# A change to a kernel

A Trainium2 kernel in raw Bass. Each change is traced through the code before it is run; then its result is given, and at the end why.

## The inputs

From the reference program:

~~~python
kernel_name = 'mk_metaformer_d1_conv_nchw384_r2_755444'
~~~

The reference program's inputs, by name, type and shape:

~~~text
x: float32 [16, 192, 32, 32]
L0_conv_weight: float32 [192, 1, 7, 7]
L0_ffn_W1: float32 [768, 192]
L0_ffn_b1: float32 [768]
L0_ffn_W2: float32 [192, 768]
L0_ffn_b2: float32 [192]
~~~

## The kernel

This version passes the check below. Parts that the changes do not touch are left out, as marked.

~~~python
import concourse.bass as bass
from concourse import mybir
from contextlib import ExitStack
F32 = mybir.dt.float32
F16 = mybir.dt.float16
ALU = mybir.AluOpType
ACT = mybir.ActivationFunctionType
AX = mybir.AxisListType
RMAX = bass.bass_isa.ReduceOp.max
P = 128
B, C, H, W = 16, 192, 32, 32
PIX = H * W
HID = 4 * C
KS, PAD = 7, 3
GROUPS = 5
C1 = C - P
HALF = PIX // 2
QTR = HALF // 2
RB = 4
NB = H // RB
NN = B * NB
PAIRS = B // 2
SG = 16
NSG = C // SG
BLK = NN * SG
CG, CU = 4, 2
NCG, NCU = C // CG, C // CU
UW = 64
WW = 3 * CU * P
XSC = 16.0
QB, QEPS = 128.0, 1e-5
CLIP = 127.99999237060547
MT = HID // P
MH = MT // 2
RP1 = HID // GROUPS // 3
RP2 = C // GROUPS
FT = (B // GROUPS * GROUPS) * 2
GT = FT // GROUPS
OW = HALF + QTR
WTN = (3 * HID + MT * C) // 2
PREP = 14
ARENA = 52544
YR, Y2R = 9, 8
YC = 3
KEPT = 4
LAGA = GT
LAGH = LAGA + 1
LAG2 = LAGH + 1
LAGE = LAG2 + 1
LAGF = LAGE + GT
MH = MT // 2
VBLK = {k: (0, 1, 2, 3, 8, 9, 10) if k < PAIRS - 2 else tuple(range(9)) for k in range(PAIRS)}
BATCH = ((0, 2), (2, 6), (6, 10), (10, 12), (12, 15))
BSTEP = (-2, -1, 0, 1, 2)
FREED = {3: 2, 4: 3, 5: 3, 6: 4, 7: 5, 8: 5}
FIRST = 12
BUFS = [u % 4 if u < FIRST else (4, 5, 0, 1, 2, 3)[(u - FIRST) % 6] for u in range(NCU)]
def build(nc, x, cw, w1, b1, w2, b2, out):
    ctx = ExitStack()
    with ctx:
        arena = ctx.enter_context(nc.sbuf_tensor("arena", [P, ARENA], F32))
        def view(at, words, dt=F32):
            v = arena[:, at:at + words]
            return v if dt == F32 else v.bitcast(dt)
        def sb(name, shape, dt=F32):
            return ctx.enter_context(nc.sbuf_tensor(name, shape, dt))
        def sem(name):
            return ctx.enter_context(nc.semaphore(name))
        kz_d = nc.dram_tensor("kz_d", (RB, NCU, 3 * CU * UW * RB), F32).ap()
        park_d = nc.dram_tensor("park_d", (2 * (B - KEPT), P, RB * C), F32).ap()
        X1 = view(0, NN * C).rearrange("p (n c) -> p n c", n=NN)
        XB = NN * C
        XN = view(XB, C * NN).rearrange("p (c n) -> p c n", c=C)
        R = XB + C * NN
        PW = 3 * PIX
        nat = [view(at, PW).rearrange("p (s n) -> p s n", s=3) for at in (XB - 2 * NB * C, R)]
        KZ = view(5 * 2 * NB * C, 6144)[0:C // 2].rearrange("p (r d s u t) -> p r d s u t", r=RB, d=3, s=2, u=UW)
        wb_at = [R + i * WW for i in range(4)] + [XB, XB + WW]
        WB = [view(at, WW).rearrange("p (d c m) -> p d c m", d=3, c=CU) for at in wb_at]
        at = XB + 2 * WW
        WT = view(at, WTN)
        W1A, W1M, W1Q = [WT[:, i * HID // 2:(i + 1) * HID // 2].bitcast(F16) for i in range(3)]
        W2T = WT[:, 3 * HID // 2:WTN].bitcast(F16).rearrange("p (m c) -> p m c", m=MT)
        at += WTN
        w1w = view(at, GROUPS * 3 * C).rearrange("p (g n) -> p g n", g=GROUPS)
        at += GROUPS * 3 * C
# ... lines 87 to 90 left out
        TT = view(XB, 2 * 3 * HALF // 2, F16).rearrange("p (r k n) -> p r k n", r=2, k=3)
        assert 3 * HALF <= 2 * WW
        at = XB + 2 * WW + WTN
        TN = view(at, 2 * RB * C).rearrange("p (r j c) -> p r j c", r=2, j=RB)
        at += 2 * RB * C
        Y2 = view(at, Y2R * OW).rearrange("p (r n) -> p r n", r=Y2R)
# ... lines 97 to 99 left out
        XL = [view(at + i * C * RB, C * RB).rearrange("p (n c) -> p n c", n=RB) for i in range(3)]
        at += 3 * C * RB
        XF = [view(at + i * C * RB, C * RB).rearrange("p (n c) -> p n c", n=RB) for i in range(2)]
        at += 2 * C * RB
        HI = view(at, MT * HALF, F16).rearrange("p (r m n) -> p r m n", r=2, m=MT)
        SA = view(at, NN * 6).rearrange("p (n k) -> p n k", n=NN)
        assert at >= XB + 7 * BLK and at + NN * 6 <= XB + 8 * BLK
        at += MT * HALF
        YB = at
        at = ARENA - 2 * P - P // 2
        assert YB + YC * MT * HALF <= at and R + PW <= at and R + 4 * WW <= at
        perm, ones, ident = view(at, P), view(at + P, P), view(at + 2 * P, P // 2, F16)
        KK = 2 * KS * KS
# ... lines 113 to 116 left out
        b2s = sb("b2s", [P, 2])
        eps = sb("eps", [P, 2])
        ST = sb("ST", [P, 2 * NB, 6])
        DF = sb("DF", [P, 2 * NB])
        SM = sb("SM", [P, NN])
        VR = sb("VR", [P, NN])
# ... lines 123 to 126 left out
        gm = sb("gm", [P, 10])
        bank = [ctx.enter_context(nc.psum_tensor(f"bank{i}", [P, 512], F32)) for i in range(8)]
# ... lines 129 to 131 left out
        t2 = [bank[2 + m // 3][:, (m % 3) * 96:(m % 3) * 96 + 95].bitcast(F16).rearrange("p (g q) -> p g q", g=GROUPS)
              for m in range(MT)]
        m1p = bank[0:2]
        m2a, m2b = bank[2], bank[3]
        tA, tB = bank[4], bank[5]
        xA, xB = bank[6], bank[7]
        consts = sem("consts"); zeroed = sem("zeroed"); ld_k = sem("ld_k"); ker_step = sem("ker_step")
        st_ker = sem("st_ker")
        ld_x = [sem(f"ld_x{i}") for i in range(2)]
        tr1 = sem("tr1"); ev_x = sem("ev_x")
# ... lines 142 to 144 left out
        ld_wb = [sem(f"ld_wb{i}") for i in range(6)]
# ... lines 146 to 150 left out
        tnv = sem("tnv"); trP = sem("trP"); trQ = sem("trQ"); thi = sem("thi"); tlo = sem("tlo")
        mm1 = sem("mm1"); ev1 = sem("ev1"); amx = sem("amx")
        gmx = sem("gmx"); gall = sem("gall"); gsc_t = sem("gsc_t"); gsc = sem("gsc")
        gelu = sem("gelu"); hiA = sem("hiA"); hiV = sem("hiV"); lo2 = sem("lo2")
        mm2 = [sem("mm2a"), sem("mm2b")]; ev2 = sem("ev2"); amx2 = sem("amx2")
        gmx2 = sem("gmx2"); gall2 = sem("gall2"); gsc2_t = sem("gsc2_t"); gsc2 = sem("gsc2")
        xps = sem("xps"); clipd = sem("clipd"); fin = sem("fin"); f15 = sem("f15")
        st_o = [sem(f"st_o{i}") for i in range(Y2R)]; st_f15 = sem("st_f15")
        block = ctx.enter_context(nc.Block())
        def x1half(h, parked):
            return X1[:, RB * h:RB * h + RB, :] if parked is None or h < 2 * KEPT else parked
        def by_rows(o):
            return o.rearrange("p (r w) -> p w r", r=RB)[:, ::-1, :]
        def yslot(u):
            r = u % YR
            at = YB + r * MT * HALF if r < YC else KEPT * NB * C + (r - YC) * MT * HALF
            return view(at, MT * HALF).rearrange("p (g n) -> p g n", n=QTR)
        def low_half(u, m0, m1):
            y = yslot(u)[:, 2 * m0:2 * m1, :].bitcast(F16)
            return y.rearrange("p g (n e) -> p g n e", e=2)[:, :, :, 0]
        def hib(u, m0, m1):
            return HI[:, u % 2, m0:m1, :].rearrange("p m (h n) -> p (m h) n", n=QTR)
        def conv_out_parts(g):
            return X1[:, :, g * CG:(g + 1) * CG], cps[g % 4][:, :].rearrange("p (c n) -> p n c", c=CG)
        def uses(u):
            return BUFS[:u + 1].count(BUFS[u])
        def user_before(u):
            return max((k for k in range(u) if BUFS[k] == BUFS[u]), default=-1)
        def mean1(k):
            return SM[:, 2 * NB * (k % 3):2 * NB * (k % 3 + 1)]
        def var1(k):
            return VR[:, 2 * NB * (k % 3):2 * NB * (k % 3 + 1)]
        def kz_rows(r):
            return [(max(0, r + 1 - RB * d), min(RB, r + 1 + KS - RB * d)) for d in range(3)]
        KZ_USED = [(1 if r == RB - 1 else 0, 2 if r == 0 else 3) for r in range(RB)]
        KER_STEPS = 7 + 2 * sum(z > a for r in range(RB) for a, z in kz_rows(r)) + 1
        def batch_of(i):
            return next(k for k, (a, z) in enumerate(BATCH) if a <= i < z)
        def taken(i):
            return batch_of(i) + 1
        @block.sync
        def _(sp):
            sp.dma_start(kraw, cw.rearrange("(p s) o a b -> p (s o) a b", s=2)).then_inc(ld_k, 16)
            def load_x(k):
                t = nat[k % 2]
                sp.dma_start(t[:, 0:2, :], x[2 * k:2 * k + 2, 0:P, :].rearrange("b c n -> c b n")).then_inc(ld_x[k % 2], 16)
                for e in range(2):
                    sp.dma_start(t[e * C1:(e + 1) * C1, 2, :], x[2 * k + e, P:C, :]).then_inc(ld_x[k % 2], 16)
            load_x(0)
            load_x(1)
            for k in range(2, PAIRS):
                sp.wait_ge(tr1, NB * (k - 1))
                load_x(k)
                if k == 3:
                    sp.wait_ge(ker_step, KER_STEPS)
                    for r, (d0, d1) in enumerate(KZ_USED):
                        sp.dma_start(kz_d[r, :, d0 * CU * UW * RB:d1 * CU * UW * RB],
                                     KZ[:, r, d0:d1, :, :, :].rearrange("p d s u t -> p (d s u t)")).then_inc(st_ker, 16)
            def load_bands(u):
                for r in range(RB):
                    d0, d1 = KZ_USED[r]
                    win = CU * UW * RB
                    src = bass.AP(kz_d.tensor, ((r * NCU + u) * 3 + d0) * win,
                                  [[RB, W], [UW * RB, CU * (d1 - d0)], [1, P]])
                    dst = WB[BUFS[u]][r * W:(r + 1) * W, d0:d1, :, :].rearrange("p d c m -> p (d c) m")
                    sp.dma_start(dst, src).then_inc(ld_wb[BUFS[u]], 16)
            sp.wait_ge(st_ker, 16 * RB)
            sp.wait_ge(tr1, NB * PAIRS)
            for u in range(NCU):
                if u >= 4:
                    sp.wait_ge(conv, 8 if BUFS[u] >= 4 and user_before(u) < 0 else user_before(u) + 1)
                load_bands(u)
            for e in range(2):
                sp.wait_ge(cev[e], NCG // 2)
            for k in range(KEPT // 2, PAIRS):
                a = 4 * (k - KEPT // 2)
                sp.dma_start(park_d[a:a + 4].rearrange("h p m -> p h m"), X1[:, 2 * NB * k:2 * NB * (k + 1), :]
                             .rearrange("p (h n) c -> p h (n c)", h=4)).then_inc(st_pk[k], 16)
            def bring_on(h):
                sp.dma_start(XL[h % 3].rearrange("p n c -> p (n c)"), park_d[h - 2 * KEPT]).then_inc(ld_l[h % 3], 16)
            def bring_back(h):
                sp.dma_start(XF[h % 2].rearrange("p n c -> p (n c)"), park_d[h - 2 * KEPT]).then_inc(ld_f[h % 2], 16)
            def store(u, slot, done):
                b, half = u // 2, u % 2
                sp.dma_start(out[b, 0:P, half * HALF:(half + 1) * HALF], Y2[:, slot, 0:HALF]).then_inc(done, 16)
                for e in range(2):
                    at = half * HALF + e * QTR
                    sp.dma_start(out[b, P:C, at:at + QTR], Y2[e * C1:(e + 1) * C1, slot, HALF:OW]).then_inc(done, 16)
# ... lines 239 to 263 left out
        def _(pool):
            def diagonal(m):
                pool.affine_select(out=m, in_=m, compare_op=ALU.not_equal, fill=1.0, base=0,
                                   pattern=[[-1, P]], channel_multiplier=1).then_inc(consts, 1)
            pool.memset(identf[:, :], 0.0).then_inc(consts, 1)
            pool.wait_ge(consts, 1)
            diagonal(identf[:, :])
            pool.memset(eps[:, 0:1], 1e-6).then_inc(consts, 1)
            pool.memset(eps[:, 1:2], 1e-5 / (XSC * XSC)).then_inc(consts, 1)
            pool.memset(view(5 * 2 * NB * C, 6144), 0.0).then_inc(zeroed, 1)
            pool.memset(ident, 0.0).then_inc(consts, 1)
            pool.wait_ge(consts, 5)
            diagonal(ident)
            pool.memset(ones, 1.0).then_inc(consts, 1)
            pool.tensor_scalar(perm.rearrange("p (w r) -> p r w", r=RB)[:, :, ::-1],
                               identf[:, :].rearrange("p (r w) -> p r w", r=RB), 1.0, None, ALU.mult).then_inc(consts, 1)
            def blanks(at, n, before):
                bufs = view(at, n * WW).rearrange("p (b d m) -> p b d m", b=n, d=3)
                pool.memset(bufs[0:W, :, 2, :], 0.0).then_inc(blank, 1)
                pool.wait_ge(blank, before + 1)
                pool.memset(bufs[P - W:P, :, 0, :], 0.0).then_inc(blank, 1)
            pool.wait_ge(tr1, NB * PAIRS)
            pool.wait_ge(consts, 8)
            blanks(R, 4, 0)
            pool.wait_ge(conv, 8)
            pool.wait_ge(blank, 2)
            blanks(XB, 2, 2)
            pool.wait_ge(blank, 4)
            for s in range(FT + LAGF):
                if 1 <= s <= FT and s % GT == 0:
                    g = s // GT - 1
                    pool.wait_ge(gmx, g + 1)
                    pool.partition_all_reduce(gm[:, 1:2], gm[:, 0:1], P, RMAX).then_inc(gall, 1)
                u = s - LAGH
                if 0 <= u < FT:
                    for e, done in enumerate((hiA, hiV)):
                        pool.wait_ge(done, u + 1)
                        pool.tensor_tensor(out=low_half(u, e * MH, (e + 1) * MH), in0=yslot(u)[:, e * MT:(e + 1) * MT, :],
                                           in1=hib(u, e * MH, (e + 1) * MH), op=ALU.subtract).then_inc(lo2, 1)
                u = s - LAGE
                if 0 <= u < FT and u % GT == GT - 1:
                    pool.wait_ge(gmx2, u // GT + 1)
                    pool.partition_all_reduce(gm[:, 7:8], gm[:, 6:7], P, RMAX).then_inc(gall2, 1)
        @block.scalar
        def _(act):
            act.dma_start(b1s[:, :], b1.rearrange("(m p) -> p m", p=P), allow_slow_non_contiguous=True).then_inc(ld_b, 16)
            act.dma_start(b2s[:, 0:1], b2[0:P].rearrange("(p o) -> p o", o=1)).then_inc(ld_b, 16)
            for e in range(2):
                act.dma_start(b2s[e * C1:(e + 1) * C1, 1:2], b2[P:C].rearrange("(p o) -> p o", o=1)).then_inc(ld_b, 16)
            act.wait_ge(consts, 4)
            def bring(k):
# ... lines 315 to 326 left out
            def deviation(k):
                act.wait_ge(var, k + 1)
                v = var1(k)
                act.activation(v, v, ACT.Sqrt, bias=eps[:, 0:1], scale=1.0 / C).then_inc(sd, 1)
            def normal1(k):
                act.wait_ge(nm, k + 1)
                for n in range(2 * NB):
                    if n not in VBLK[k]:
                        b = 2 * NB * k + n
                        last = act.activation(XN[:, :, b], X1[:, b, :], ACT.Identity, bias=mean1(k)[:, n:n + 1],
                                              scale=var1(k)[:, n:n + 1])
                last.then_inc(xnA, 1)
# ... lines 339 to 345 left out
            def conv_out(g):
                act.wait_ge(conv, 2 * (g + 1))
                dst, src = conv_out_parts(g)
                act.activation(dst, src, ACT.Copy).then_inc(cev[0], 1)
            def sign(dst, src, mean):
                act.activation(dst, src, ACT.Sign, bias=mean, scale=1.0).then_inc(prep_sign, 1)
            for g in range(0, NCG, 2):
                conv_out(g)
                if g == 24:
                    for q in range(GROUPS):
                        act.dma_start(w1w[0:RP1, q, :], w1[q * 3 * RP1:(q + 1) * 3 * RP1, :]
                                      .rearrange("(p r) c -> p (r c)", r=3)).then_inc(ld_w, 16)
                        act.dma_start(w2w[0:RP2, q, :], w2[q * RP2:(q + 1) * RP2, :]).then_inc(ld_w, 16)
                if g == 38:
                    act.wait_ge(prep_mean, 2)
# ... lines 361 to 366 left out
            def x_alone(h):
                act.wait_ge(xps, h + 1)
                act.activation(Y2[:, Y2R - 2 + h, 0:HALF], xA[:, :], ACT.Copy).then_inc(f15, 1)
                act.activation(Y2[:, Y2R - 2 + h, HALF:OW], xB[:, 0:QTR], ACT.Copy).then_inc(f15, 1)
            def deviation2(k):
                a, z = BATCH[k]
                cols = slice(a * NB, z * NB)
                act.wait_ge(var, PAIRS + k + 1)
                act.activation(VR[:, cols], VR[:, cols], ACT.Sqrt, bias=eps[:, 1:2],
                               scale=1.0 / (C * XSC * XSC)).then_inc(sd, 1)
            def token_high(h):
                if h >= 2:
                    act.wait_ge(mm1, MT * (h - 1))
                act.wait_ge(trP, h + 1)
                act.activation(TT[:, h % 2, 0, :], tA[:, :], ACT.Copy).then_inc(thi, 1)
                act.wait_ge(trQ, h + 1)
                act.activation(TT[:, h % 2, 1, :], tB[:, :], ACT.Copy).then_inc(thi, 1)
            def hidden(s, m):
                c = s * MT + m
                act.wait_ge(mm1, c + 1)
                if m == 0:
                    if s >= YR:
                        act.wait_ge(mm2[1], s - YR + 1)
                    elif s >= YC:
                        act.wait_ge(st_pk[KEPT // 2 + s - YC], 16)
                        act.wait_ge(f15, 4)
                        act.wait_ge(var, PAIRS + FREED[s])
                act.activation(yslot(s)[:, 2 * m:2 * m + 2, :], m1p[c % 2][:, :].rearrange("p (h n) -> p h n", h=2),
                               ACT.Identity, bias=b1s[:, m:m + 1], scale=1.0).then_inc(ev1, 1)
            def gelus(u, part):
                act.wait_ge(gsc, u // GT + 1)
                y = yslot(u)[:, 4 * part:4 * part + 4, :]
                act.activation(y, y, ACT.Gelu, scale=gm[:, 5:6]).then_inc(gelu, 1)
            def high(u):
                act.wait_ge(gelu, 3 * (u + 1))
                if u >= 2:
                    act.wait_ge(mm2[1], u - 1)
                act.activation(hib(u, 0, MH), yslot(u)[:, 0:MT, :], ACT.Copy).then_inc(hiA, 1)
            def result(u):
                if u >= Y2R:
                    act.wait_ge(st_o[u % Y2R], 48 * (u // Y2R))
                elif u >= Y2R - 2:
                    act.wait_ge(st_f15, 48 * (u - Y2R + 3))
                act.wait_ge(mm2[0], u + 1)
                act.activation(Y2[:, u % Y2R, 0:HALF], m2a[:, :], ACT.Identity, bias=b2s[:, 0:1], scale=1.0).then_inc(ev2, 1)
                act.wait_ge(mm2[1], u + 1)
                act.activation(Y2[:, u % Y2R, HALF:OW], m2b[:, 0:QTR], ACT.Identity, bias=b2s[:, 1:2], scale=1.0).then_inc(ev2, 1)
            for s in range(-2, FT + LAGF):
                if s == -2:
                    x_alone(0)
                    x_alone(1)
                if s == -2:
                    deviation2(0)
                u, first = s - LAGA, (s - LAGA) % GT == 0
                if 0 <= s - LAGH < FT:
                    high(s - LAGH)
                if 0 <= s - LAGE < FT:
                    result(s - LAGE)
                for m in range(MT):
                    if 0 <= s < FT:
                        hidden(s, m)
                    if m == 1 and 0 <= s + 1 < FT:
                        token_high(s + 1)
                    if m % 2 and 0 <= u < FT and not first:
                        gelus(u, m // 2)
                    for k in range(1, len(BATCH)):
                        if BSTEP[k] + 1 == s and m == 3:
                            deviation2(k)
                if 0 <= u < FT and first:
                    for part in range(3):
                        gelus(u, part)
        @block.vector
        def _(dve):
            v = nc.vector
            dve.wait_ge(ld_k, 16)
            rev = slice(None, None, -1)
            def rot(s, k):
                w = kraw[:, s, :, :]
                if k == 1:
                    return w[:, :, rev].rearrange("p a b -> p b a")
                if k == 2:
                    return w[:, rev, rev]
                return w[:, rev, :].rearrange("p a b -> p b a")
# ... lines 450 to 467 left out
            MIX = 15
            def have(kk):
                k = max(0, kk - PAIRS)
                return min(kk, PAIRS) * 2 * NB + sum(q - p for p, q in BATCH[:k]) * NB
# ... lines 472 to 481 left out
            def stats1(k):
                dve.wait_ge(ev_x, NB * (k + 1))
                if k >= 3:
                    dve.wait_ge(xnA, k - 2)
                    dve.wait_ge(xnV, k - 2)
                for n in range(2 * NB):
                    v.bn_stats(ST[:, n, :], X1[:, 2 * NB * k + n, :]).then_inc(bn, 1)
                merge(k, ST[:, 0:2 * NB, :], DF[:, 0:2 * NB], mean1(k), var1(k))
# ... lines 490 to 505 left out
            def weight_sums():
                dve.wait_ge(ld_w, 32 * GROUPS)
                v.reduce_sum(wsum[0:RP1, 0:GROUPS], w1w[0:RP1, :, :], axis=AX.X).then_inc(prep_sum, 1)
                v.reduce_sum(wsum[0:RP2, GROUPS:], w2w[0:RP2, :, :], axis=AX.X).then_inc(prep_sum, 1)
# ... lines 510 to 517 left out
            def weight_copies(part):
                dve.wait_ge(prep_t, part + 1)
                n = GROUPS * 3 * RP1
                if part == 0:
                    for dst in (W1A, W1M, W1Q):
                        v.memset(dst[:, n:], 0.0).then_inc(prep_done, 1)
                    for dst, src, ch in ((W1A, t1a, slice(0, P)), (W1Q, t1b, slice(0, P)), (W1M, t1a, slice(0, C1)),
                                         (W1M, t1b, slice(C1, P))):
                        o = dst[ch, 0:n].rearrange("p (g q r) -> p g r q", g=GROUPS, r=3)
                        i = src[ch, :].rearrange("p (g r q) -> p g r q", g=GROUPS, r=3)[:, :, :, 0:RP1]
                        v.tensor_copy(o, i).then_inc(prep_done, 1)
                else:
                    v.memset(W2T[:, :, GROUPS * RP2:], 0.0).then_inc(prep_done, 1)
                    for m in range(MT):
                        v.tensor_copy(W2T[:, m, 0:GROUPS * RP2].rearrange("p (g q) -> p g q", g=GROUPS),
                                      t2[m]).then_inc(prep_done, 1)
            def lower_statistics(a, z):
                for n in range(a, z):
                    v.bn_stats(SA[:, n, :], X1[:, n, 0:P]).then_inc(bnA, 1)
            per = NN // 8
            for g in range(NCG):
                if g % 2:
                    dve.wait_ge(conv, 2 * (g + 1))
                    dst, src = conv_out_parts(g)
                    v.tensor_copy(dst, src).then_inc(cev[1], 1)
                if g == 32:
                    for e in range(2):
# ... lines 545 to 590 left out
            def scales(k):
                a, z = BATCH[k]
                cols = slice(a * NB, z * NB)
                dve.wait_ge(sd, PAIRS + k + 1)
                v.reciprocal(VR[:, cols], VR[:, cols]).then_inc(rs, 1)
                dve.wait_ge(rs, PAIRS + k + 1)
                v.tensor_tensor(out=SM[:, cols], in0=SM[:, cols], in1=VR[:, cols], op=ALU.mult).then_inc(nm, 1)
            def normal(h):
                i, half = h // 2, h % 2
                dve.wait_ge(nm, PAIRS + taken(i))
                if i >= KEPT:
                    dve.wait_ge(ld_l[h % 3], 16 * ((h - 2 * KEPT) // 3 + 1))
                if h >= 2:
                    dve.wait_ge(trQ, h - 1)
                x1 = x1half(h, XL[h % 3])
                for jj in range(RB):
                    n = RB * h + jj
                    last = v.tensor_scalar(TN[:, h % 2, jj, :], x1[:, jj, :], VR[:, n:n + 1], SM[:, n:n + 1], ALU.mult, ALU.add)
                last.then_inc(tnv, 1)
            def token_low(h):
                t = TT[:, h % 2, :, :]
                dve.wait_ge(thi, 2 * h + 2)
                v.tensor_tensor(out=t[:, 2, :], in0=tB[:, :], in1=t[:, 1, :], op=ALU.subtract).then_inc(tlo, 1)
                dve.wait_ge(tlo, 2 * h + 1)
                v.tensor_tensor(out=t[0:C1, 1, :], in0=tA[0:C1, :], in1=t[0:C1, 0, :], op=ALU.subtract).then_inc(tlo, 1)
            def high(u):
                dve.wait_ge(gelu, 3 * (u + 1))
                if u >= 2:
                    dve.wait_ge(mm2[1], u - 1)
                v.tensor_copy(hib(u, MH, MT), yslot(u)[:, MT:2 * MT, :]).then_inc(hiV, 1)
            def largest(u):
                dve.wait_ge(ev1, MT * (u + 1))
                v.tensor_reduce(am[:, u % GT:u % GT + 1], yslot(u), AX.XY, ALU.max, apply_absolute_value=True).then_inc(amx, 1)
                if u % GT == GT - 1:
                    g = u // GT + 1
                    dve.wait_ge(amx, u + 1)
                    v.tensor_reduce(gm[:, 0:1], am[:, :], AX.X, ALU.max).then_inc(gmx, 1)
                    dve.wait_ge(gall, g)
                    v.tensor_scalar(gm[:, 2:3], gm[:, 1:2], 1.0 / XSC, QEPS, ALU.mult, ALU.add).then_inc(gsc_t, 1)
                    v.reciprocal(gm[:, 3:4], gm[:, 1:2]).then_inc(gsc_t, 1)
                    dve.wait_ge(gsc_t, 4 * g - 2)
                    v.reciprocal(gm[:, 2:3], gm[:, 2:3]).then_inc(gsc_t, 1)
                    dve.wait_ge(gsc_t, 4 * g - 1)
                    v.tensor_scalar(gm[:, 4:5], gm[:, 2:3], QB / XSC, None, ALU.mult).then_inc(gsc_t, 1)
                    dve.wait_ge(gsc_t, 4 * g)
                    if g >= 2:
                        dve.wait_ge(gelu, 3 * GT * (g - 1))
                    v.tensor_scalar(gm[:, 5:6], gm[:, 3:4], CLIP, gm[:, 4:5], ALU.mult, ALU.min).then_inc(gsc, 1)
            def largest2(u):
                dve.wait_ge(ev2, 2 * (u + 1))
                v.tensor_reduce(am2[:, u % GT:u % GT + 1], Y2[:, u % Y2R, :], AX.X, ALU.max,
                                apply_absolute_value=True).then_inc(amx2, 1)
                if u % GT == GT - 1:
                    dve.wait_ge(amx2, u + 1)
                    v.tensor_reduce(gm[:, 6:7], am2[:, :], AX.X, ALU.max).then_inc(gmx2, 1)
            def final(u):
                if u % GT == 0:
                    g = u // GT + 1
                    dve.wait_ge(gall2, g)
                    v.tensor_scalar(gm[:, 8:9], gm[:, 7:8], QEPS, None, ALU.add).then_inc(gsc2_t, 1)
                    dve.wait_ge(gsc2_t, 2 * g - 1)
                    v.reciprocal(gm[:, 8:9], gm[:, 8:9]).then_inc(gsc2_t, 1)
                    dve.wait_ge(gsc2_t, 2 * g)
                    v.tensor_scalar(gm[:, 9:10], gm[:, 8:9], QB, None, ALU.mult).then_inc(gsc2, 1)
                    dve.wait_ge(gsc2, g)
                y = Y2[:, u % Y2R, :]
                v.tensor_scalar(y, y, gm[:, 9:10], CLIP, ALU.mult, ALU.min).then_inc(clipd, 1)
                dve.wait_ge(xps, 2 + u + 1)
                dve.wait_ge(clipd, u + 1)
                v.scalar_tensor_tensor(out=y[:, 0:HALF], in0=y[:, 0:HALF], scalar=-CLIP, in1=xA[:, :], op0=ALU.max, op1=ALU.add)
                v.scalar_tensor_tensor(out=y[:, HALF:OW], in0=y[:, HALF:OW], scalar=-CLIP, in1=xB[:, 0:QTR],
                                       op0=ALU.max, op1=ALU.add).then_inc(fin, 1)
            for e in range(2):
                dve.wait_ge(cev[e], NCG // 2)
            for s in range(-2, FT + LAGF):
                for k in range(1, len(BATCH)):
                    if BSTEP[k] + 2 == s:
                        scales(k)
                if 0 <= s + 1 < FT:
                    token_low(s + 1)
                if 0 <= s - LAGH < FT:
                    high(s - LAGH)
                if s >= -1 and s + 2 < FT:
                    normal(s + 2)
                if 1 <= s <= FT:
                    largest(s - 1)
                for k in range(len(BATCH)):
                    if BSTEP[k] == s:
                        statistics(k)
                if s == -2:
                    scales(0)
                    normal(0)
                if s == -1:
                    weight_copies(1)
                if 0 <= s - LAGF < FT:
                    final(s - LAGF)
                if 0 <= s - LAGE < FT:
                    largest2(s - LAGE)
        @block.tensor
        def _(pe):
            t = nc.tensor
            pe.wait_ge(consts, 2)
            for k in range(PAIRS):
                pe.wait_ge(ld_x[k % 2], 48 * (k // 2 + 1))
                for j in range(NB):
                    n = NB * k + j
                    if n >= 8:
                        pe.wait_ge(ev_x, n - 7)
                    o = bank[n % 8][:, 0:2 * C].rearrange("p (b c) -> p b c", b=2)
                    cols = slice(j * P, (j + 1) * P)
# ... lines 701 to 741 left out
            def x_back(h, parked):
                x1 = x1half(h, parked)
                for jj in range(RB):
                    t.transpose(by_rows(xA[:, jj * P:(jj + 1) * P]), x1[:, jj, 0:P], identf[:, :])
                for jj in range(2):
                    t.transpose(by_rows(xB[:, jj * P:(jj + 1) * P]), x1[:, 2 + jj, C1:C], identf[:, :])
                for jj in range(2):
                    last = t.transpose(by_rows(xB[0:C1, jj * P:(jj + 1) * P]), x1[:, jj, P:C], identf[:, :])
                last.then_inc(xps, 1)
            def tokens(h):
                pe.wait_ge(tnv, h + 1)
                if h >= 1:
                    pe.wait_ge(tlo, 2 * h)
                for jj in range(RB):
                    last = t.transpose(by_rows(tA[:, jj * P:(jj + 1) * P]), TN[:, h % 2, jj, 0:P], identf[:, :])
                last.then_inc(trP, 1)
                for jj in range(RB):
                    last = t.transpose(by_rows(tB[:, jj * P:(jj + 1) * P]), TN[:, h % 2, jj, C1:C], identf[:, :])
                last.then_inc(trQ, 1)
            def hidden(s, m):
                c = s * MT + m
                if m == 0:
                    pe.wait_ge(tlo, 2 * s + 2)
                if c >= 2:
                    pe.wait_ge(ev1, c - 1)
                o = m1p[c % 2][:, :]
                fs = slice(m * P, (m + 1) * P)
                t.matmul(o, W1A[:, fs], TT[:, s % 2, 0, :], start=True, stop=False)
                t.matmul(o, W1M[:, fs], TT[:, s % 2, 1, :], start=False, stop=False)
                t.matmul(o, W1Q[:, fs], TT[:, s % 2, 2, :], start=False, stop=True).then_inc(mm1, 1)
            def lower(u, m):
                if m == 0 and u >= 1:
                    pe.wait_ge(ev2, 2 * u)
                if m % MH == 0:
                    pe.wait_ge(lo2, 2 * u + m // MH + 1)
                o = m2a[:, :].rearrange("p (h n) -> p h n", h=2)
                for n, src in enumerate((hib(u, m, m + 1), low_half(u, m, m + 1))):
                    last = t.matmul(o, W2T[:, m, 0:P], src, start=(m == n == 0), stop=(m == MT - 1 and n == 1))
                if m == MT - 1:
                    last.then_inc(mm2[0], 1)
            def upper(u):
                for m in range(MT):
                    for n, src in enumerate((hib(u, m, m + 1), low_half(u, m, m + 1))):
                        for e in range(2):
                            last = t.matmul(m2b[e * C1:(e + 1) * C1, 0:QTR], W2T[:, m, P:C], src[:, e, :],
                                            start=(m == n == 0), stop=(m == MT - 1 and n == 1))
                last.then_inc(mm2[1], 1)
            for e in range(2):
                pe.wait_ge(cev[e], NCG // 2)
            for s in range(-2, FT + LAGF):
                if s == -2:
                    pe.wait_ge(prep_sign, 2 * GROUPS)
                    for m in range(MT):
                        for q in range(GROUPS):
                            last = t.transpose(t2[m][:, q, :], w2s[q][0:RP2, m, :], ident[0:RP2, 0:RP2])
                    last.then_inc(prep_t, 1)
                    for half in range(2):
                        if half:
                            pe.wait_ge(f15, 2)
                        x_back(FT + half, None)
                    continue
                u = s - LAGF
                if 0 <= u < FT:
                    pe.wait_ge(f15, 4)
                    if u:
                        pe.wait_ge(fin, u)
                    if u >= 2 * KEPT:
                        pe.wait_ge(ld_f[u % 2], 16 * ((u - 2 * KEPT) // 2 + 1))
                    x_back(u, XF[u % 2])
                if 0 <= s + 1 < FT:
                    tokens(s + 1)
                if s == 0:
                    pe.wait_ge(prep_done, PREP)
                    pe.wait_ge(bias_step, 1)
                u = s - LAG2
                for m in range(MT):
                    if 0 <= s < FT:
                        hidden(s, m)
                    if 0 <= u < FT:
                        lower(u, m)
                if 0 <= u < FT:
                    upper(u)
def kernel(x, L0_conv_weight, L0_ffn_W1, L0_ffn_b1, L0_ffn_W2, L0_ffn_b2):
    import numpy as np
    import concourse.bacc as bacc
    from concourse.bass_utils import run_bass_kernel_spmd
    nc = bacc.Bacc("TRN2", target_bir_lowering=False, num_devices=1)
    arrays, args = {}, []
    for name, a in (("x", np.asarray(x).reshape(B, C, PIX)), ("cw", L0_conv_weight), ("w1", L0_ffn_W1),
                    ("b1", L0_ffn_b1), ("w2", L0_ffn_W2), ("b2", L0_ffn_b2)):
        a = np.ascontiguousarray(a)
        arrays[name] = a
        args.append(nc.dram_tensor(name, a.shape, mybir.dt.from_np(a.dtype), kind="ExternalInput").ap())
    out = nc.dram_tensor("out", (B, C, PIX), F32, kind="ExternalOutput").ap()
    build(nc, *args, out)
    r = run_bass_kernel_spmd(nc, [arrays], core_ids=[0])
    return r.results[0]["out"].reshape(B, C, H, W)
~~~

## The check

Each version is built for the chip and then run in the instruction-level simulator with its race detector on. The run must end, and the outputs must be finite and agree with the reference within bounds. A version can fail by a data race, a semaphore race, a deadlock, NaN or inf, wrong values, a read of memory that it has not written, or a refusal by the build. The simulator fills memory that was never written with NaN and refuses most reads of bytes that still belong to an earlier tile. The race detector takes semaphore waits and drains, with what follows from them, as order. Queue order serves between TensorE's matmuls and transposes, except in the row-tile case below; on another engine it does not order a compute instruction's write after an earlier compute instruction's read, whatever the distance. It also counts as data races, when nothing orders them, two engines on one PSUM bank and 32-partition quadrant, reads included; two matmuls from different row tiles of one tiling mode into one bank and quadrant; and two Pool instructions in which different Q7 cores both read or both write the same 16 partitions, the cores being counted from each operand's start partition. A wait on an engine's compute instruction covers its earlier compute instructions. Most reads of SBUF or PSUM bytes last written under another tensor's name are refused, padding included.

## Change 1, to the kernel above

~~~diff
--- before.py
+++ after.py
@@ -31,14 +31,13 @@
 QB, QEPS = 128.0, 1e-5
 CLIP = 127.99999237060547
 MT = HID // P
-MH = MT // 2
 RP1 = HID // GROUPS // 3
 RP2 = C // GROUPS
 FT = (B // GROUPS * GROUPS) * 2
 GT = FT // GROUPS
 OW = HALF + QTR
-WTN = (3 * HID + MT * C) // 2
-PREP = 14
+WTN = (3 * HID + MT * C) // 2 + C
+PREP = 15
 ARENA = 52544
 YR, Y2R = 9, 8
 YC = 3
@@ -48,7 +47,7 @@
 LAG2 = LAGH + 1
 LAGE = LAG2 + 1
 LAGF = LAGE + GT
-MH = MT // 2
+MF = 1
 VBLK = {k: (0, 1, 2, 3, 8, 9, 10) if k < PAIRS - 2 else tuple(range(9)) for k in range(PAIRS)}
 BATCH = ((0, 2), (2, 6), (6, 10), (10, 12), (12, 15))
 BSTEP = (-2, -1, 0, 1, 2)
@@ -80,7 +79,8 @@
         at = XB + 2 * WW
         WT = view(at, WTN)
         W1A, W1M, W1Q = [WT[:, i * HID // 2:(i + 1) * HID // 2].bitcast(F16) for i in range(3)]
-        W2T = WT[:, 3 * HID // 2:WTN].bitcast(F16).rearrange("p (m c) -> p m c", m=MT)
+        W2T = WT[:, 3 * HID // 2:WTN - C].bitcast(F16).rearrange("p (m c) -> p m c", m=MT)
+        W2F = WT[:, WTN - C:WTN]
         at += WTN
         w1w = view(at, GROUPS * 3 * C).rearrange("p (g n) -> p g n", g=GROUPS)
         at += GROUPS * 3 * C
@@ -101,10 +101,10 @@
         at += 3 * C * RB
         XF = [view(at + i * C * RB, C * RB).rearrange("p (n c) -> p n c", n=RB) for i in range(2)]
         at += 2 * C * RB
-        HI = view(at, MT * HALF, F16).rearrange("p (r m n) -> p r m n", r=2, m=MT)
+        HI = view(at, (MT - MF) * HALF, F16).rearrange("p (r m n) -> p r m n", r=2, m=MT - MF)
         SA = view(at, NN * 6).rearrange("p (n k) -> p n k", n=NN)
-        assert at >= XB + 7 * BLK and at + NN * 6 <= XB + 8 * BLK
-        at += MT * HALF
+        assert at + NN * 6 <= XB + 8 * BLK and at >= XB + 4 * BLK
+        at += (MT - MF) * HALF
         YB = at
         at = ARENA - 2 * P - P // 2
         assert YB + YC * MT * HALF <= at and R + PW <= at and R + 4 * WW <= at
@@ -151,10 +151,10 @@
         tnv = sem("tnv"); trP = sem("trP"); trQ = sem("trQ"); thi = sem("thi"); tlo = sem("tlo")
         mm1 = sem("mm1"); ev1 = sem("ev1"); amx = sem("amx")
         gmx = sem("gmx"); gall = sem("gall"); gsc_t = sem("gsc_t"); gsc = sem("gsc")
-        gelu = sem("gelu"); hiA = sem("hiA"); hiV = sem("hiV"); lo2 = sem("lo2")
+        gelu = sem("gelu"); hi2 = sem("hi2"); lo2 = sem("lo2")
         mm2 = [sem("mm2a"), sem("mm2b")]; ev2 = sem("ev2"); amx2 = sem("amx2")
         gmx2 = sem("gmx2"); gall2 = sem("gall2"); gsc2_t = sem("gsc2_t"); gsc2 = sem("gsc2")
-        xps = sem("xps"); clipd = sem("clipd"); fin = sem("fin"); f15 = sem("f15")
+        xps = sem("xps"); fin = sem("fin"); f15 = sem("f15")
         st_o = [sem(f"st_o{i}") for i in range(Y2R)]; st_f15 = sem("st_f15")
         block = ctx.enter_context(nc.Block())
         def x1half(h, parked):
@@ -169,7 +169,7 @@
             y = yslot(u)[:, 2 * m0:2 * m1, :].bitcast(F16)
             return y.rearrange("p g (n e) -> p g n e", e=2)[:, :, :, 0]
         def hib(u, m0, m1):
-            return HI[:, u % 2, m0:m1, :].rearrange("p m (h n) -> p (m h) n", n=QTR)
+            return HI[:, u % 2, m0 - MF:m1 - MF, :].rearrange("p m (h n) -> p (m h) n", n=QTR)
         def conv_out_parts(g):
             return X1[:, :, g * CG:(g + 1) * CG], cps[g % 4][:, :].rearrange("p (c n) -> p n c", c=CG)
         def uses(u):
@@ -188,6 +188,14 @@
             return next(k for k, (a, z) in enumerate(BATCH) if a <= i < z)
         def taken(i):
             return batch_of(i) + 1
+        def load_bands(q, u, rows):
+            for r in rows:
+                d0, d1 = (1 if r == RB - 1 else 0), (2 if r == 0 else 3)
+                win = CU * UW * RB
+                src = bass.AP(kz_d.tensor, ((r * NCU + u) * 3 + d0) * win,
+                              [[RB, W], [UW * RB, CU * (d1 - d0)], [1, P]])
+                dst = WB[BUFS[u]][r * W:(r + 1) * W, d0:d1, :, :].rearrange("p d c m -> p (d c) m")
+                q.dma_start(dst, src).then_inc(ld_wb[BUFS[u]], 16)
         @block.sync
         def _(sp):
             sp.dma_start(kraw, cw.rearrange("(p s) o a b -> p (s o) a b", s=2)).then_inc(ld_k, 16)
@@ -206,20 +214,12 @@
                     for r, (d0, d1) in enumerate(KZ_USED):
                         sp.dma_start(kz_d[r, :, d0 * CU * UW * RB:d1 * CU * UW * RB],
                                      KZ[:, r, d0:d1, :, :, :].rearrange("p d s u t -> p (d s u t)")).then_inc(st_ker, 16)
-            def load_bands(u):
-                for r in range(RB):
-                    d0, d1 = KZ_USED[r]
-                    win = CU * UW * RB
-                    src = bass.AP(kz_d.tensor, ((r * NCU + u) * 3 + d0) * win,
-                                  [[RB, W], [UW * RB, CU * (d1 - d0)], [1, P]])
-                    dst = WB[BUFS[u]][r * W:(r + 1) * W, d0:d1, :, :].rearrange("p d c m -> p (d c) m")
-                    sp.dma_start(dst, src).then_inc(ld_wb[BUFS[u]], 16)
             sp.wait_ge(st_ker, 16 * RB)
             sp.wait_ge(tr1, NB * PAIRS)
             for u in range(NCU):
                 if u >= 4:
                     sp.wait_ge(conv, 8 if BUFS[u] >= 4 and user_before(u) < 0 else user_before(u) + 1)
-                load_bands(u)
+                load_bands(sp, u, (0, 1))
             for e in range(2):
                 sp.wait_ge(cev[e], NCG // 2)
             for k in range(KEPT // 2, PAIRS):
@@ -294,12 +294,6 @@
                     g = s // GT - 1
                     pool.wait_ge(gmx, g + 1)
                     pool.partition_all_reduce(gm[:, 1:2], gm[:, 0:1], P, RMAX).then_inc(gall, 1)
-                u = s - LAGH
-                if 0 <= u < FT:
-                    for e, done in enumerate((hiA, hiV)):
-                        pool.wait_ge(done, u + 1)
-                        pool.tensor_tensor(out=low_half(u, e * MH, (e + 1) * MH), in0=yslot(u)[:, e * MT:(e + 1) * MT, :],
-                                           in1=hib(u, e * MH, (e + 1) * MH), op=ALU.subtract).then_inc(lo2, 1)
                 u = s - LAGE
                 if 0 <= u < FT and u % GT == GT - 1:
                     pool.wait_ge(gmx2, u // GT + 1)
@@ -349,8 +343,17 @@
                 act.activation(dst, src, ACT.Copy).then_inc(cev[0], 1)
             def sign(dst, src, mean):
                 act.activation(dst, src, ACT.Sign, bias=mean, scale=1.0).then_inc(prep_sign, 1)
+            act.wait_ge(st_ker, 16 * RB)
+            act.wait_ge(tr1, NB * PAIRS)
+            for u in range(4):
+                load_bands(act, u, (2, 3))
+            loaded = 4
             for g in range(0, NCG, 2):
                 conv_out(g)
+                while loaded < NCU and (8 if BUFS[loaded] >= 4 and user_before(loaded) < 0 else user_before(loaded) + 1) \
+                        <= 2 * (g + 1):
+                    load_bands(act, loaded, (2, 3))
+                    loaded += 1
                 if g == 24:
                     for q in range(GROUPS):
                         act.dma_start(w1w[0:RP1, q, :], w1[q * 3 * RP1:(q + 1) * 3 * RP1, :]
@@ -397,44 +400,49 @@
                 act.wait_ge(gsc, u // GT + 1)
                 y = yslot(u)[:, 4 * part:4 * part + 4, :]
                 act.activation(y, y, ACT.Gelu, scale=gm[:, 5:6]).then_inc(gelu, 1)
-            def high(u):
-                act.wait_ge(gelu, 3 * (u + 1))
-                if u >= 2:
+            def high(u, part):
+                if part == 0 and u >= 2:
                     act.wait_ge(mm2[1], u - 1)
-                act.activation(hib(u, 0, MH), yslot(u)[:, 0:MT, :], ACT.Copy).then_inc(hiA, 1)
-            def result(u):
-                if u >= Y2R:
-                    act.wait_ge(st_o[u % Y2R], 48 * (u // Y2R))
-                elif u >= Y2R - 2:
-                    act.wait_ge(st_f15, 48 * (u - Y2R + 3))
-                act.wait_ge(mm2[0], u + 1)
-                act.activation(Y2[:, u % Y2R, 0:HALF], m2a[:, :], ACT.Identity, bias=b2s[:, 0:1], scale=1.0).then_inc(ev2, 1)
-                act.wait_ge(mm2[1], u + 1)
-                act.activation(Y2[:, u % Y2R, HALF:OW], m2b[:, 0:QTR], ACT.Identity, bias=b2s[:, 1:2], scale=1.0).then_inc(ev2, 1)
+                act.wait_ge(gelu, 3 * u + part + 1)
+                m0, m1 = max(MF, 2 * part), 2 * part + 2
+                act.activation(hib(u, m0, m1), yslot(u)[:, 2 * m0:2 * m1, :], ACT.Copy).then_inc(hi2, 1)
+            def result(u, part):
+                if part == 0:
+                    if u >= Y2R:
+                        act.wait_ge(st_o[u % Y2R], 48 * (u // Y2R))
+                    elif u >= Y2R - 2:
+                        act.wait_ge(st_f15, 48 * (u - Y2R + 3))
+                    act.wait_ge(mm2[0], u + 1)
+                    act.activation(Y2[:, u % Y2R, 0:HALF], m2a[:, :], ACT.Identity, bias=b2s[:, 0:1], scale=1.0).then_inc(ev2, 1)
+                else:
+                    act.wait_ge(mm2[1], u + 1)
+                    act.activation(Y2[:, u % Y2R, HALF:OW], m2b[:, 0:QTR], ACT.Identity, bias=b2s[:, 1:2], scale=1.0) \
+                        .then_inc(ev2, 1)
             for s in range(-2, FT + LAGF):
                 if s == -2:
                     x_alone(0)
                     x_alone(1)
                 if s == -2:
                     deviation2(0)
-                u, first = s - LAGA, (s - LAGA) % GT == 0
-                if 0 <= s - LAGH < FT:
-                    high(s - LAGH)
-                if 0 <= s - LAGE < FT:
-                    result(s - LAGE)
+                u, k, w = s - LAGA, s - LAGH, s - LAGE
+                if 0 <= w < FT:
+                    result(w, 0)
                 for m in range(MT):
                     if 0 <= s < FT:
                         hidden(s, m)
-                    if m == 1 and 0 <= s + 1 < FT:
+                    if m in (0, 1, 3) and 0 <= k < FT:
+                        high(k, min(m, 2))
+                    if m == 0 and 0 <= w < FT:
+                        result(w, 1)
+                    if m == 2 and 0 <= s + 1 < FT:
                         token_high(s + 1)
-                    if m % 2 and 0 <= u < FT and not first:
-                        gelus(u, m // 2)
-                    for k in range(1, len(BATCH)):
-                        if BSTEP[k] + 1 == s and m == 3:
-                            deviation2(k)
-                if 0 <= u < FT and first:
-                    for part in range(3):
-                        gelus(u, part)
+                    if m >= 4 and 0 <= u < FT:
+                        gelus(u, m - 4)
+                    for b in range(1, len(BATCH)):
+                        if BSTEP[b] + 1 == s and m == 3:
+                            deviation2(b)
+                if 0 <= u < FT:
+                    gelus(u, 2)
         @block.vector
         def _(dve):
             v = nc.vector
@@ -528,7 +536,11 @@
                         v.tensor_copy(o, i).then_inc(prep_done, 1)
                 else:
                     v.memset(W2T[:, :, GROUPS * RP2:], 0.0).then_inc(prep_done, 1)
-                    for m in range(MT):
+                    v.memset(W2F[:, GROUPS * RP2:], 0.0).then_inc(prep_done, 1)
+                    for m in range(MF):
+                        v.tensor_copy(W2F[:, 0:GROUPS * RP2].rearrange("p (g q) -> p g q", g=GROUPS),
+                                      t2[m]).then_inc(prep_done, 1)
+                    for m in range(MF, MT):
                         v.tensor_copy(W2T[:, m, 0:GROUPS * RP2].rearrange("p (g q) -> p g q", g=GROUPS),
                                       t2[m]).then_inc(prep_done, 1)
             def lower_statistics(a, z):
@@ -613,11 +625,11 @@
                 v.tensor_tensor(out=t[:, 2, :], in0=tB[:, :], in1=t[:, 1, :], op=ALU.subtract).then_inc(tlo, 1)
                 dve.wait_ge(tlo, 2 * h + 1)
                 v.tensor_tensor(out=t[0:C1, 1, :], in0=tA[0:C1, :], in1=t[0:C1, 0, :], op=ALU.subtract).then_inc(tlo, 1)
-            def high(u):
-                dve.wait_ge(gelu, 3 * (u + 1))
-                if u >= 2:
-                    dve.wait_ge(mm2[1], u - 1)
-                v.tensor_copy(hib(u, MH, MT), yslot(u)[:, MT:2 * MT, :]).then_inc(hiV, 1)
+            def low(u, part):
+                dve.wait_ge(hi2, 3 * u + (2 if part == 0 else 3))
+                m0, m1 = (MF, MT // 2) if part == 0 else (MT // 2, MT)
+                v.tensor_tensor(out=low_half(u, m0, m1), in0=yslot(u)[:, 2 * m0:2 * m1, :], in1=hib(u, m0, m1),
+                                op=ALU.subtract).then_inc(lo2, 1)
             def largest(u):
                 dve.wait_ge(ev1, MT * (u + 1))
                 v.tensor_reduce(am[:, u % GT:u % GT + 1], yslot(u), AX.XY, ALU.max, apply_absolute_value=True).then_inc(amx, 1)
@@ -648,32 +660,38 @@
                     g = u // GT + 1
                     dve.wait_ge(gall2, g)
                     v.tensor_scalar(gm[:, 8:9], gm[:, 7:8], QEPS, None, ALU.add).then_inc(gsc2_t, 1)
-                    dve.wait_ge(gsc2_t, 2 * g - 1)
+                    v.reciprocal(gm[:, 2:3], gm[:, 7:8]).then_inc(gsc2_t, 1)
+                    dve.wait_ge(gsc2_t, 4 * g - 3)
                     v.reciprocal(gm[:, 8:9], gm[:, 8:9]).then_inc(gsc2_t, 1)
-                    dve.wait_ge(gsc2_t, 2 * g)
-                    v.tensor_scalar(gm[:, 9:10], gm[:, 8:9], QB, None, ALU.mult).then_inc(gsc2, 1)
+                    dve.wait_ge(gsc2_t, 4 * g - 1)
+                    v.tensor_scalar(gm[:, 8:9], gm[:, 8:9], QB, None, ALU.mult).then_inc(gsc2_t, 1)
+                    dve.wait_ge(gsc2_t, 4 * g)
+                    v.tensor_scalar(gm[:, 9:10], gm[:, 2:3], CLIP, gm[:, 8:9], ALU.mult, ALU.min).then_inc(gsc2, 1)
                     dve.wait_ge(gsc2, g)
                 y = Y2[:, u % Y2R, :]
-                v.tensor_scalar(y, y, gm[:, 9:10], CLIP, ALU.mult, ALU.min).then_inc(clipd, 1)
                 dve.wait_ge(xps, 2 + u + 1)
-                dve.wait_ge(clipd, u + 1)
-                v.scalar_tensor_tensor(out=y[:, 0:HALF], in0=y[:, 0:HALF], scalar=-CLIP, in1=xA[:, :], op0=ALU.max, op1=ALU.add)
-                v.scalar_tensor_tensor(out=y[:, HALF:OW], in0=y[:, HALF:OW], scalar=-CLIP, in1=xB[:, 0:QTR],
-                                       op0=ALU.max, op1=ALU.add).then_inc(fin, 1)
+                v.scalar_tensor_tensor(out=y[:, 0:HALF], in0=y[:, 0:HALF], scalar=gm[:, 9:10], in1=xA[:, :], op0=ALU.mult, op1=ALU.add)
+                v.scalar_tensor_tensor(out=y[:, HALF:OW], in0=y[:, HALF:OW], scalar=gm[:, 9:10], in1=xB[:, 0:QTR],
+                                       op0=ALU.mult, op1=ALU.add).then_inc(fin, 1)
             for e in range(2):
                 dve.wait_ge(cev[e], NCG // 2)
             for s in range(-2, FT + LAGF):
                 for k in range(1, len(BATCH)):
                     if BSTEP[k] + 2 == s:
                         scales(k)
+                first = s % GT == 0
+                if first and 1 <= s <= FT:
+                    largest(s - 1)
+                if 0 <= s - LAGF < FT:
+                    final(s - LAGF)
+                if not first and 1 <= s <= FT:
+                    largest(s - 1)
+                if 0 <= s - LAGH < FT:
+                    low(s - LAGH, 0)
                 if 0 <= s + 1 < FT:
                     token_low(s + 1)
-                if 0 <= s - LAGH < FT:
-                    high(s - LAGH)
                 if s >= -1 and s + 2 < FT:
                     normal(s + 2)
-                if 1 <= s <= FT:
-                    largest(s - 1)
                 for k in range(len(BATCH)):
                     if BSTEP[k] == s:
                         statistics(k)
@@ -682,8 +700,8 @@
                     normal(0)
                 if s == -1:
                     weight_copies(1)
-                if 0 <= s - LAGF < FT:
-                    final(s - LAGF)
+                if 0 <= s - LAGH < FT:
+                    low(s - LAGH, 1)
                 if 0 <= s - LAGE < FT:
                     largest2(s - LAGE)
         @block.tensor
@@ -769,21 +787,31 @@
                 t.matmul(o, W1A[:, fs], TT[:, s % 2, 0, :], start=True, stop=False)
                 t.matmul(o, W1M[:, fs], TT[:, s % 2, 1, :], start=False, stop=False)
                 t.matmul(o, W1Q[:, fs], TT[:, s % 2, 2, :], start=False, stop=True).then_inc(mm1, 1)
+            def products(u, m):
+                if m < MF:
+                    return ((W2F, yslot(u)[:, 2 * m:2 * m + 2, :]),)
+                return ((W2T[:, m, :], hib(u, m, m + 1)), (W2T[:, m, :], low_half(u, m, m + 1)))
             def lower(u, m):
-                if m == 0 and u >= 1:
-                    pe.wait_ge(ev2, 2 * u)
-                if m % MH == 0:
-                    pe.wait_ge(lo2, 2 * u + m // MH + 1)
+                if m == 0:
+                    pe.wait_ge(gelu, 3 * u + 1)
+                    if u >= 1:
+                        pe.wait_ge(ev2, 2 * u - 1)
+                if m == MF:
+                    pe.wait_ge(lo2, 2 * u + 1)
+                if m == MT // 2:
+                    pe.wait_ge(lo2, 2 * u + 2)
                 o = m2a[:, :].rearrange("p (h n) -> p h n", h=2)
-                for n, src in enumerate((hib(u, m, m + 1), low_half(u, m, m + 1))):
-                    last = t.matmul(o, W2T[:, m, 0:P], src, start=(m == n == 0), stop=(m == MT - 1 and n == 1))
+                for n, (wt, src) in enumerate(products(u, m)):
+                    last = t.matmul(o, wt[:, 0:P], src, start=(m == n == 0), stop=(m == MT - 1 and n == 1))
                 if m == MT - 1:
                     last.then_inc(mm2[0], 1)
             def upper(u):
+                if u >= 1:
+                    pe.wait_ge(ev2, 2 * u)
                 for m in range(MT):
-                    for n, src in enumerate((hib(u, m, m + 1), low_half(u, m, m + 1))):
+                    for n, (wt, src) in enumerate(products(u, m)):
                         for e in range(2):
-                            last = t.matmul(m2b[e * C1:(e + 1) * C1, 0:QTR], W2T[:, m, P:C], src[:, e, :],
+                            last = t.matmul(m2b[e * C1:(e + 1) * C1, 0:QTR], wt[:, P:C], src[:, e, :],
                                             start=(m == n == 0), stop=(m == MT - 1 and n == 1))
                 last.then_inc(mm2[1], 1)
             for e in range(2):
@@ -800,25 +828,26 @@
                             pe.wait_ge(f15, 2)
                         x_back(FT + half, None)
                     continue
-                u = s - LAGF
-                if 0 <= u < FT:
-                    pe.wait_ge(f15, 4)
-                    if u:
-                        pe.wait_ge(fin, u)
-                    if u >= 2 * KEPT:
-                        pe.wait_ge(ld_f[u % 2], 16 * ((u - 2 * KEPT) // 2 + 1))
-                    x_back(u, XF[u % 2])
-                if 0 <= s + 1 < FT:
-                    tokens(s + 1)
+                v, u = s + 1 - LAGF, s - LAG2
+                if s == -1:
+                    tokens(0)
                 if s == 0:
                     pe.wait_ge(prep_done, PREP)
                     pe.wait_ge(bias_step, 1)
-                u = s - LAG2
                 for m in range(MT):
                     if 0 <= s < FT:
                         hidden(s, m)
                     if 0 <= u < FT:
                         lower(u, m)
+                    if m == 1 and 0 <= s < FT - 1:
+                        tokens(s + 1)
+                    if m == 3 and 0 <= v < FT:
+                        pe.wait_ge(f15, 4)
+                        if v:
+                            pe.wait_ge(fin, v)
+                        if v >= 2 * KEPT:
+                            pe.wait_ge(ld_f[v % 2], 16 * ((v - 2 * KEPT) // 2 + 1))
+                        x_back(v, XF[v % 2])
                 if 0 <= u < FT:
                     upper(u)
 def kernel(x, L0_conv_weight, L0_ffn_W1, L0_ffn_b1, L0_ffn_W2, L0_ffn_b2):
~~~

### Trace

1. Hunks in order.
   - Constants: both `MH` lines go, `MF = 1` arrives, `WTN` grows by C = 192 words, `PREP` becomes 15.
   - Arena: `W2T` ends 192 words early, `W2F` is a new fp32 view, `HI` holds five m per slot, the `SA` assert is relaxed.
   - Semaphores: `hiA`, `hiV`, `clipd` go; `hi2` arrives.
   - `hib` is offset by `MF`; `load_bands` takes a queue and rows. SP loads rows 0,1, ACT rows 2,3, both on `ld_wb`.
   - Pool: the subtraction leaves.
   - ACT: `high` in three parts, `result` in two, new order of `gelus` and `token_high`.
   - DVE: `W2F` filled, `low` replaces `high`, `final` rewritten, order changed.
   - PE: `products`, new waits in `lower`/`upper`, `tokens` and `x_back` moved inside the m loop.

2. Constants used: MT=6, FT=30, GT=6, LAGA=6, LAGH=7, LAG2=8, LAGE=9, LAGF=15. Is `MH` still used? Its printed uses (Pool loop, both `high`, `lower`) are all replaced.

3. Space. Relative to XB: 2*WW=1536, WTN=1920 gives 3456, TN gives 4992, Y2 gives 11136, XL and XF add 3840, so `HI` and `SA` start at 14976 if the left-out lines advance only past Y2. `SA` ends at 15744, below 8*BLK=16384, and remains in block 7. `HI` needs 2*5*512 f16 = 2560 words, as given. YB moves down 320 words. The prep buffers based on the same `at` move by 192 together with TN, Y2, XL and XF. `w1w` starts at 3456; channels below 100 (12800 words) are consumed at g=24, so the shifted load stays in freed bytes, given `w2w` follows it.

4. `W2F`: are all read bytes written? The memset covers columns 190..191, the copy 0..189 from `t2[0]`. Increments: part 0 gives 3+4=7, part 1 gives 1+1+1+5=8, total 15 = `PREP`. `W2T[:, 0]` columns 0..189 stay unwritten, but `products` uses `W2F` for m=0. The matmul has both operands fp32 (`W2F` and `yslot`), output 512 columns in one bank. `start` falls at m=n=0 once, and the later fp16 matmuls add. In `upper` the two e halves lie on partitions 0-63 and 64-127, different quadrants, so each start clears only its own bits, as the Trainium skill's PSUM page states for zero regions.

5. Shared `ld_wb`. Can a next load's increments satisfy an earlier wait? A buffer is reloaded on SP after `conv >= user_before(u)+1` and on ACT only when that bound is at most the `2*(g+1)` already awaited. Both follow the PE's use, which presumably needs all 64 counts (`conv_group` is left out). Four DMAs of 16 still arrive per use. ACT also waits `st_ker` 64 and `tr1` 64 before its first load.

6. Can ACT's loading starve itself? Start: loaded 4. g=0 waits conv 2; then u=4 (bound 1) and u=5 (2) load, u=6 (3) does not. g=2 waits conv 6, which needs u 0..5: loaded. Limit 6 loads up to u=9. g=4 waits 10; limit 10 loads through u=15, u=12,13 having bound 8. g=6 waits 14; limit 14 loads through 19. Thereafter loaded = limit+6 against a need of limit+4; at g=44 limit 90 loads u=95. At g=38 ACT waits `prep_mean` with u<84 loaded; DVE may advance through g=41. `weight_means` is left out, and its call site is not printed; this is an unproved corner.

7. The split. `gelus(u, p)` covers m 2p, 2p+1. `high(k,0)` takes m=1, `high(k,1)` m=2,3, `high(k,2)` m=4,5, waiting `gelu` 3k+1, 3k+2, 3k+3. `low(k,0)` takes m=1,2 after hi2 3k+2; `low(k,1)` m=3..5 after 3k+3. `high(k,2)` reads y 8:12 while `low(k,0)` writes y 2:6: disjoint, and `high(k,1)` is finished. PE waits lo2 2u+1 at m=1 and 2u+2 at m=3, matching. m=0 waits gelu 3u+1. HI reuse: part 0 waits `mm2[1]` u-1. Slot reuse: ACT `hidden` waits `mm2[1]` s-8, after all of PE's reads.

8. The low write is in place, an fp16 in the word's low half with fp32 in0 at the same word. It is one-to-one, and `tensor_tensor` has no 2-port mode (the Trainium skill's VectorE page), so no half-split reorders it. The earlier DVE read by `largest(u)` precedes through amx, gsc, gelu, hi2.

9. ev2 counts: ACT emits (w,0),(w,1) alternately. `lower(u,0)` waits 2u-1, exactly `result(u-1,0)` on m2a; `upper` waits 2u for m2b. Neither bank is written under a read.

10. `final`. gsc2_t gains 4 per group: add 4g-3, reciprocal 4g-2, reciprocal 4g-1, mult 4g; waits 4g-3, 4g-1, 4g cover each read. gm[:,2:3] is shared with `largest`, used at s=6,12,..,30, while `final` uses it at s=15,21,..; the readers are awaited by gsc_t 4g and gsc2. Is the gm[:,9:10] rewrite at `final(6)` ordered after the reads in `final(5)`? Without `clipd`, gall2 2 covers it. That follows gmx2 2, issued by `largest2(11)` at s=20, after `final(5)` in the same step; a wait on it covers the earlier DVE reads. gm[:,9:10] = min(CLIP/max, QB/(max+eps)), so |y| times it stays within CLIP up to rounding: the clip is redundant. Each `scalar_tensor_tensor` has only one PSUM tensor.

11. Deadlock, middle step s=20. PE: `hidden(20,0)`, `lower(12,0)` needs ev2 23, `result(11,0)`, first thing on ACT at s=20. m=1: `tokens(21)` needs tnv 22 and tlo 42, both DVE s=19. m=3: `x_back(6)` needs fin 6, `final(5)` at DVE s=20, whose xps came from PE s=19 m=3. DVE then `low(13,0)` needs ACT m=1, `token_low(21)` needs ACT m=2, which needs `tokens(21)` at PE m=1, then `low(13,1)` needs ACT m=3, whose PE `hidden(20,3)` precedes `x_back`. No cycle.

12. Group step s=30: `largest(29)` needs gelu 72, finished at ACT s=29, and Pool's gall 5; then `final(15)`; ACT `gelus(24,0)` at m=4 gets gsc 5. Start: s=-1 PE `tokens(0)` needs tnv 1 from DVE s=-2; DVE `token_low(0)` gets thi 2 from ACT m=2; then `weight_copies(1)`, so PE s=0 gets prep_done 15. End: `tokens(29)` at s=28, `x_back(29)` at s=43, `final(29)` at s=44.

13. `x_back(v)` still waits fin v, f15 4 and `ld_f`. SP's bring-back loop is left out; `x_back` needs the same events as before, one PE step earlier, so only an SP order tied to later tokens could block it.

14. Forecast: a pass. The riskiest new access is the unguarded rewrite of gm[:,9:10], closed by `dve.wait_ge(gall2, g)`. The residual risk is in the left-out SP loop and `weight_means`, where a stall would be a deadlock.

Verdict before the run: it passes the check (chance of passing: 84 in 100).

### Result

The version passed the check. It also gave the right result on a Trainium2 chip.

## Why change 1 passed

A near version deadlocked:

~~~text
DeadlockException: Deadlock detected!
simulate(): machine quiescent with 35 timeline(s) still parked — deadlock:
  core 0 I-1358: parked on SemWait { wait: SyncWait { sync_type: semaphore, id: 158, ant_name: Some("mm1"), wait_mode: sem_ge_imm, wait_value: Some(56), wait_reg: None }, receive_overhead_ns: 8 }
  core 0 I-3189: parked on SemWait { wait: SyncWait { sync_type: semaphore, id: 166, ant_name: Some("hi2"), wait_mode: sem_ge_imm, wait_value: Some(8), wait_reg: None }, receive_overhead_ns: 7 }
  core 0 I-408: parked on SemWait { wait: SyncWait { sync_type: semaphore, id: 153, ant_name: Some("tnv"), wait_mode: sem_ge_imm, wait_value: Some(12), wait_reg: None }, receive_overhead_ns: 0 }
[cut]
~~~

From that version to this one:

~~~diff
--- before.py
+++ after.py
@@ -426,4 +426,6 @@
                     deviation2(0)
                 u, k, w = s - LAGA, s - LAGH, s - LAGE
+                if 0 <= w < FT:
+                    result(w, 0)
                 for m in range(MT):
                     if 0 <= s < FT:
@@ -431,6 +433,6 @@
                     if m in (0, 1, 3) and 0 <= k < FT:
                         high(k, min(m, 2))
-                    if m < 2 and 0 <= w < FT:
-                        result(w, m)
+                    if m == 0 and 0 <= w < FT:
+                        result(w, 1)
                     if m == 2 and 0 <= s + 1 < FT:
                         token_high(s + 1)
@@ -794,5 +796,5 @@
                     pe.wait_ge(gelu, 3 * u + 1)
                     if u >= 1:
-                        pe.wait_ge(ev2, 2 * u)
+                        pe.wait_ge(ev2, 2 * u - 1)
                 if m == MF:
                     pe.wait_ge(lo2, 2 * u + 1)
@@ -805,4 +807,6 @@
                     last.then_inc(mm2[0], 1)
             def upper(u):
+                if u >= 1:
+                    pe.wait_ge(ev2, 2 * u)
                 for m in range(MT):
                     for n, (wt, src) in enumerate(products(u, m)):
~~~

The tightest spot is the PE–ACT handshake inside one step. With u = s - 8 and w = u - 1, PE's `lower(u, 0)` runs between `hidden(s, 0)` and `hidden(s, 1)`, so what it awaits must sit on ACT before ACT's own `hidden(s, 1)`.

The final code keeps this: `result(w, 0)` leads the step, `result(w, 1)` falls at `m == 0`, and `lower` waits only `ev2` 2u - 1. The 2u wait stands in `upper`, after all the `hidden` products.

The near version put `result(w, 1)` at m = 1, behind `hidden(s, 1)`, while `lower` waited 2u. At s = 9, u = 1, w = 0: PE awaits `ev2` 2, due from `result(0, 1)`. ACT sits before it, in `hidden(9, 1)`, awaiting `mm1` 9*6 + 1 + 1 = 56, exactly I-1358's value. PE issues that product only after `lower(1, 0)`.

I-3189's `hi2` 8 = 3*2 + 2 is `low(2, 0)`, stuck because `high(2, 1)` follows the same `hidden`. PE's own park is likely in the cut part; the `tnv` 12 waiter is not among the printed lines. By the code, either the earlier `result(w, 1)` or the split wait alone breaks the cycle (not run).

The trace in hindsight. The forecast was right. Step 11 decided it: it placed `lower(12,0)` on `ev2` 23, `result(11,0)`, ahead of ACT's first `hidden`; step 9 matched both `ev2` counts. Recounted: 2*12 - 1 = 23, `prep_done` 7 + 8 = 15, offsets 3456 and 14976, loads through 95 at limit 90. 

Step 14 ranked the gm[:,9:10] rewrite as riskiest, whereas the near run shows the `ev2` handshake was the fragile place. Steps 5, 6 and 13 leaned on the left-out `conv_group`, `weight_means` and SP loop, and step 3 on left-out offsets; the pass settles those doubts for the simulator, and the chip gave the right result.

To carry over. When an engine's evacuation is interleaved with its per-m work, check for each wait of the consumer inside step m that the awaited increment stands on the other engine before that engine's wait for the consumer's step m + 1.
